# A change to a kernel

A Trainium2 kernel in Tile for eight cores. Each change is traced through the code before it is run; then its result is given, and at the end why.

## The inputs

From the reference program:

~~~python
kernel_name = 'mk_vit_tower_cls_d1_tok_img1024_r4_0a2d14'
~~~

The reference program's inputs, by name, type and shape, before any split over the cores:

~~~text
x: bfloat16 [64, 3, 96, 96]
cls_tok: bfloat16 [1, 1, 256]
L0_tok_W: bfloat16 [256, 768]
L0_tok_b: bfloat16 [256]
L0_attn_W_key: bfloat16 [256, 256]
L0_attn_W_query: bfloat16 [256, 256]
L0_attn_W_value: bfloat16 [256, 256]
L0_attn_W_proj: bfloat16 [256, 256]
L0_ffn_weight: bfloat16 [256, 256]
L0_ffn_bias: bfloat16 [256]
~~~

## The kernel

This version passes the check below.

~~~python
import ml_dtypes
import numpy as np
from concourse import bass_isa
import concourse.tile as tile
from concourse import mybir
from concourse import replica_groups as rg
F32 = mybir.dt.float32
BF16 = mybir.dt.bfloat16
OP = mybir.AluOpType
ACT = mybir.ActivationFunctionType
AX = mybir.AxisListType
REDMAX = bass_isa.ReduceOp.max
GROUPS = [list(range(8))]
T = 37
NT = 8 * T
H = NT // 2
U = 99
def input_shard_spec():
    return {"x": (("core_a", "core_b", "hbm"), None, None, None)}
def _consts():
    import jax.numpy as jnp
    d = 128
    w = jnp.power(10000.0 * jnp.ones(d, dtype=jnp.float32), 2.0 * jnp.arange(d, dtype=jnp.float32) / d)
    pos = np.asarray(jnp.stack([jnp.sin(w), jnp.cos(w)], axis=1).reshape(-1), dtype=np.float32)
    pos = np.concatenate([pos - pos.mean(), pos.mean(keepdims=True)])
    hi = pos.astype(ml_dtypes.bfloat16)
    lo = (pos - hi.astype(np.float32)).astype(ml_dtypes.bfloat16)
    cls = (np.arange(NT) % T) == 0
    ind = np.stack([~cls / 256.0, cls / 256.0, ~cls * 1.0, ~cls * 1.0]).astype(ml_dtypes.bfloat16)
    return np.stack([hi, lo]), ind
def _peer(arm):
    me = arm.logical
    root = rg.logical_to_physical_core_id(me - me % 8, arm.node_id_4)
    peer = rg.CoreAddress.from_physical(root)
    mask = rg.get_dma_mask_from_physical(arm.pa.phys, root)
    return peer.pnc, peer.rid, mask
def kernel(tc: tile.TileContext, ins: dict, outs: list) -> None:
    nc = tc.nc
    cpos, cind = _consts()
    cdram = (nc.inline_tensor(cpos, name="kpos"), nc.inline_tensor(cind, name="kind"))
    with tc.sbuf_pool(name="sb", bufs=1) as sb, tc.psum_pool(name="ps", bufs=1) as pool:
        n = [0]
        def ps(shape, dt, name, bank):
            n[0] += 1
            return pool.tile(shape, dt, name=f"{name}_{n[0]}", tag=f"{name}_{n[0]}", offset=2048 * bank)
        every = sb.tile([128, 32], F32, name="every")
        G = sb.tile([U, 7, 3, 256], BF16, name="G")
        every2 = sb.tile([128, 24], F32, name="every2")
        G2 = sb.tile([U, 8, 768], BF16, name="G2")
        with tc.collective(replica_groups=GROUPS, shared_outs=[every[:], G[:], every2[:], G2[:]], sems=6) as cc:
            with tc.manual_schedule():
                _main(tc, nc, ins, outs[0], cdram, sb, ps, every, G, every2, G2, cc)
def _main(tc, nc, ins, out, cdram, sb, ps, every, G, every2, G2, cc):
    v, s, g, pe, sy = nc.vector, nc.scalar, nc.gpsimd, nc.tensor, nc.sync
    x = ins["x"]
    W = sb.tile([128, 2, 768], BF16, name="W")
    xs = sb.tile([96, 3, 768], BF16, name="xs")
    def load_x(eng, c):
        eng.dma_start(out=xs[:, c, :], in_=x[:, c, :, :].rearrange("n h w -> n (h w)").rearrange("n (k f) -> n k f", f=768))
    wn = {}
    def load_w(eng, name):
        t = sb.tile([128, 2, 256], BF16, name="n_" + name)
        eng.dma_start(out=t[:], in_=ins[name][:, :].rearrange("(h p) c -> p h c", p=128))
        wn[name] = t
    s.preload_act_table_set("natural_log_exp_and_others")
    sy.dma_start(out=W[:], in_=ins["L0_tok_W"][:, :].rearrange("(h p) d -> p h d", p=128))
    load_x(s, 0)
    load_x(sy, 1)
    load_x(s, 2)
    load_w(sy, "L0_attn_W_key")
    ind = sb.tile([4, NT], BF16, name="ind")
    crow = sb.tile([4, 257], BF16, name="crow")
    s.dma_start(out=crow[2:4], in_=cdram[0][:, :])
    s.dma_start(out=ind[:], in_=cdram[1][:, :])
    load_w(s, "L0_attn_W_query")
    load_w(sy, "L0_attn_W_value")
    load_w(sy, "L0_attn_W_proj")
    load_w(sy, "L0_ffn_weight")
    warm = sb.tile([128, 512], BF16, name="warm")
    v.memset(warm[:], 0.0)
    identf = sb.tile([128, 128], F32, name="identf")
    v.memset(identf[:], 0.0)
    rb = sb.tile([2, 256], BF16, name="rb")
    fb = sb.tile([1, 256], BF16, name="fb")
    g.dma_start(out=rb[0:1], in_=ins["L0_tok_b"][:].rearrange("(o c) -> o c", o=1))
    g.dma_start(out=rb[1:2], in_=ins["cls_tok"][0, :, :])
    g.affine_select(out=identf[:], in_=identf[:], pattern=[[1, 128]], compare_op=OP.not_equal, fill=1.0, base=0, channel_multiplier=-1)
    g.dma_start(out=fb[:], in_=ins["L0_ffn_bias"][:].rearrange("(o c) -> o c", o=1))
    pwarm = ps([128, 512], F32, "pwarm", 7)
    for _ in range(7):
        pe.matmul(pwarm[:], warm[:, 0:128], warm[:], start=True, stop=True)
    cmat = sb.tile([128, 2, 256], BF16, name="cmat")
    v.memset(cmat[:], -1.0 / 256.0)
    ones = sb.tile([128, 128], BF16, name="ones")
    v.memset(ones[:], 1.0 / 256.0)
    ident = sb.tile([128, 128], BF16, name="ident")
    v.tensor_copy(out=ident[:], in_=identf[:])
    for kt in range(2):
        v.tensor_scalar(out=cmat[:, kt, kt * 128 : kt * 128 + 128], in0=identf[:], scalar1=-1.0 / 256.0, scalar2=None, op0=OP.add)
    par = sb.tile([128, 2], F32, name="par")
    for r in range(2):
        v.tensor_reduce(out=par[:, r : r + 1], in_=identf[:].rearrange("p (h r d) -> p r h d", r=2, d=16)[:, r], axis=AX.XY, op=OP.add)
    ones1 = sb.tile([1, 128], BF16, name="ones1")
    epsc = sb.tile([128, 1], F32, name="epsc")
    sel = sb.tile([64, 2, 64], BF16, name="sel")
    mrow = sb.tile([64, 8, T], BF16, name="mrow")
    onesblk = sb.tile([128, 32], BF16, name="onesblk")
    vblk = sb.tile([128, 8, 8, 32], BF16, name="vblk")
    dT = sb.tile([128, 2, 300], BF16, name="dT")
    sq = sb.tile([128, 2, NT], BF16, name="sq")
    xn = [sb.tile([128, 2, H + 27], BF16, name=f"xn{i}") for i in range(2)]
    km = [sb.tile([128, 2, 4, 2, 64], BF16, name=f"km{i}") for i in range(2)]
    qT = [sb.tile([128, 2, H], BF16, name=f"qT{i}") for i in range(2)]
    OT = sb.tile([128, 300, 2], BF16, name="OT")
    mean = sb.tile([1, 300], BF16, name="mean")
    xq = sb.tile([128, 3, 2, 100], BF16, name="xq")
    am = sb.tile([128, 4], F32, name="am")
    wa0 = sb.tile([128, 1], F32, name="wa0")
    wa = sb.tile([128, 4], F32, name="wa")
    g.memset(epsc[:], 1e-5)
    g.memset(ones1[:], 1.0)
    g.memset(mrow[:], 0.0)
    g.affine_select(out=mrow[:], in_=mrow[:], pattern=[[0, 8], [1, T]], compare_op=OP.is_ge, fill=-1e30, base=0, channel_multiplier=-1)
    def pool_rest():
        g.partition_all_reduce(wa[:, 0:1], wa0[:], channels=128, reduce_op=REDMAX)
        for r in range(2):
            g.tensor_copy(out=sel[:, r, :], in_=identf[0:64, 0:64])
        for i in range(2):
            g.memset(xn[i][:, :, H:], 0.0)
            g.memset(km[i][:].rearrange("p h n r k -> p (h n r) k")[:, :, T:64], 0.0)
        g.memset(dT[:, :, NT:], 0.0)
        g.memset(OT[:, NT:], 0.0)
        g.memset(mean[:, NT:], 0.0)
        g.memset(am[:], 1e-12)
        g.memset(onesblk[:], 0.0)
        g.memset(onesblk[0:64, 0:16], 256.0)
        g.memset(onesblk[64:128, 16:32], 256.0)
        g.memset(vblk[:], 0.0)
    xr = sb.tile([96, 3, 6, 128], BF16, name="xr")
    xT = sb.tile([128, 3, 6, 96], BF16, name="xT")
    wT = sb.tile([128, 6, 256], BF16, name="wT")
    Wv = W[:].rearrange("p h (a k c) -> p h c a k", a=2, c=3)
    def copy(eng, dst, src):
        eng.copy(out=dst, in_=src) if eng is s else eng.tensor_copy(out=dst, in_=src)
    def reorder(c):
        v.tensor_copy(
            out=xr[:, c].rearrange("p w (h q) -> p w h q", h=8),
            in_=xs[:, c, :].rearrange("p (h w q) -> p w h q", h=8, w=6),
        )
    def xprep(c, eng):
        px = ps([128, 6, 96], BF16, "px", 4 + c)
        for w in range(6):
            pe.transpose(out=px[:, w, :], in_=xr[:, c, w], identity=ident[0:96, 0:96])
        copy(eng, xT[:, c], px[:])
    wpm = sb.tile([128, 8], BF16, name="wpm")
    nm = sb.tile([128, 6], F32, name="nm")
    def wmeans():
        p = ps([128, 6], F32, "pcw", 0)
        for q in range(6):
            for kt in range(2):
                pe.matmul(p[:, q : q + 1], Wv[:, kt, q // 2, q % 2, :], ones[:, 0:1], start=(kt == 0), stop=(kt == 1))
        return p
    pws = {}
    def wprep(c):
        pw = ps([128, 2, 256], BF16, "pw", 1 + c)
        for a in range(2):
            for kt in range(2):
                pe.transpose(out=pw[:, a, kt * 128 : kt * 128 + 128], in_=Wv[:, kt, c, a, :], identity=ident[:])
        pws[c] = pw
    def wcopy(c):
        for a in range(2):
            q = 2 * c + a
            s.activation(out=wT[:, q, :], in_=pws[c][:, a], func=ACT.Identity, bias=nm[:, q : q + 1])
    def tpose(t, name, bank):
        p = ps([128, 2, 256], BF16, "p_" + name, bank)
        for kt in range(2):
            for hf in range(2):
                pe.transpose(out=p[:, kt, hf * 128 : hf * 128 + 128], in_=t[:, hf, kt * 128 : kt * 128 + 128], identity=ident[:])
        return p
    def wtile(name):
        return sb.tile([128, 2, 256], BF16, name="t_" + name)
    def scale_of(a):
        v.reciprocal(out=a[:, 1:2], in_=a[:, 0:1])
        v.tensor_scalar(out=a[:, 2:3], in0=a[:, 1:2], scalar1=448.0 * 2**20, scalar2=448.0 * 2**20, op0=OP.mult, op1=OP.min)
    wkT, wqT, wvT, wfT, wpc = wtile("wk"), wtile("wq"), wtile("wv"), wtile("wf"), wtile("wpc")
    wn_f = wn["L0_ffn_weight"]
    msum = sb.tile([2, 1], F32, name="msum")
    def patch(c, dst, lhs, nh):
        for a in range(2):
            q = 2 * c + a
            rhs = xT[:, c].rearrange("p w (nh a) -> p a nh w", a=2)[:, a, nh]
            for k, (d, l) in enumerate(zip(dst, lhs(q))):
                pe.matmul(d, l, rhs, start=(q == 0 and k == 0), stop=False, skip_group_check=True)
    def inner(p):
        return p.rearrange("p (n t) -> p n t", t=T)[:, :, 1:T]
    pcw = wmeans()
    reorder(0)
    wprep(0)
    v.tensor_scalar(out=nm[:], in0=pcw[:], scalar1=-1.0, scalar2=None, op0=OP.mult)
    v.tensor_copy(out=wpm[:, 2:8], in_=pcw[:])
    wcopy(0)
    reorder(1)
    reorder(2)
    xprep(0, v)
    wprep(1)
    wcopy(1)
    xprep(1, v)
    wprep(2)
    wcopy(2)
    v.tensor_reduce(out=msum[:], in_=rb[:], axis=AX.X, op=OP.add)
    xprep(2, v)
    v.tensor_scalar(out=crow[0:2, 0:256], in0=rb[:], scalar1=256.0, scalar2=msum[:], op0=OP.mult, op1=OP.subtract)
    v.tensor_copy(out=crow[0:2, 256:257], in_=msum[:])
    v.tensor_reduce(out=wa0[:], in_=wn_f[:], axis=AX.XY, op=OP.max, apply_absolute_value=True)
    pool_rest()
    wp = wn["L0_attn_W_proj"]
    cut = (slice(0, H), slice(H, NT))
    rs = sb.tile([128, NT], F32, name="rs")
    pd = [ps([128, 2, 256], F32, "pd", i) for i in range(2)]
    def patch_d(c, i):
        dst = [inner(pd[i][:, hf, 0:H]) for hf in range(2)]
        patch(c, dst, lambda q: [wT[:, q, hf * 128 : hf * 128 + 128] for hf in range(2)], slice(24 * i, 24 * i + 24))
    def rows(dst, lhs, c):
        m = c.stop - c.start
        pe.matmul(inner(dst[:, 0:m]), lhs, inner(ind[:, c]), start=False, stop=True, skip_group_check=True)
        pe.matmul(dst[:, 0:m:T], lhs, ind[:, c.start : c.stop : T], start=False, stop=True, skip_group_check=True)
    def rows_d(i):
        for hf in range(2):
            rows(pd[i][:, hf], crow[:, hf * 128 : hf * 128 + 128], cut[i])
    pvar = {}
    def square1(i):
        s.activation(out=sq[:, :, cut[i]], in_=pd[i][:, :, 0:H], func=ACT.Square)
    def variance(i, bank):
        pvar[i] = ps([128, 512], F32, "pvar", bank)
        for kt in range(2):
            pe.matmul(pvar[i][:, 0:H], ones[:], sq[:, kt, cut[i]], start=(kt == 0), stop=(kt == 1))
    def rstd(i):
        s.activation(out=rs[:, cut[i]], in_=pvar[i][:, 0:H], func=ACT.Ln, bias=epsc[:])
        s.activation(out=rs[:, cut[i]], in_=rs[:, cut[i]], func=ACT.Exp, scale=-0.5)
    def rowsave(i):
        v.tensor_copy(out=dT[:, :, cut[i]], in_=pd[i][:, :, 0:H])
    def normal(i):
        c = cut[i]
        v.tensor_tensor(out=xn[i][:, :, 0:H], in0=dT[:, :, c], in1=rs[:, c].rearrange("p (o c) -> p o c", o=1).to_broadcast([128, 2, H]), op=OP.mult)
    def qk(w, i, name, bank):
        p = ps([128, 2, H], F32, name, bank)
        for hf in range(2):
            for kt in range(2):
                pe.matmul(p[:, hf, :], w[:, kt, hf * 128 : hf * 128 + 128], xn[i][:, kt, 0:H], start=(kt == 0), stop=(kt == 1))
        return p
    def kevac(p, i, r, eng):
        src = p[:].rearrange("p h (n t) -> p h n t", t=T)
        dst = km[i][:, :, :, r, 0:T]
        m = par[:, r : r + 1]
        if eng is s:
            s.activation(out=dst, in_=src, func=ACT.Copy, scale=m)
        else:
            v.tensor_scalar(out=dst, in0=src, scalar1=m, scalar2=None, op0=OP.mult)
    def qevac(p, i):
        v.tensor_copy(out=qT[i][:], in_=p[:])
    pv = {}
    def vmat(i, b0, b1):
        for r, b in enumerate((b0, b1)):
            pv[i, r] = ps([128, 4, 128], F32, "pv", b)
        for n in range(4):
            for kt in range(2):
                for r in range(2):
                    pe.matmul(pv[i, r][64 * r : 64 * r + 64, n, :], xn[i][:, kt, n * T : n * T + 64], wvT[:, kt].rearrange("p (h r d) -> p r h d", r=2, d=16)[:, r], start=(kt == 0), stop=(kt == 1))
    def vevac(i, r, eng):
        rows = slice(64 * r, 64 * r + 64)
        dst = vblk[rows, 4 * i : 4 * i + 4, :, 16 * r : 16 * r + 16].rearrange("p n h d -> p (n h) d")
        copy(eng, dst, pv[i, r][rows].rearrange("p n (h d) -> p (n h) d", d=16))
    E = [[sb.tile([128, 4, 2, 2, T], BF16, name=f"E{i}{b}") for b in range(2)] for i in range(2)]
    rec = sb.tile([128, 2, 4, 2, T], F32, name="rec")
    pS, pD, pO = {}, {}, {}
    span = sb.tile([128, 8], F32, name="span")
    def masks(i, b, bank):
        pS[i, b] = ps([128, 2, 512], F32, "pS", bank)
        for j in range(2):
            pe.matmul(pS[i, b][:, j, 0:NT], sel[:].rearrange("p a k -> p (a k)"), mrow[:].rearrange("p a q -> p (a q)"), start=True, stop=False, skip_group_check=True)
    def scores(i, b):
        for n in range(4):
            for hf in range(2):
                for j in range(2):
                    r = slice(32 * (2 * b + j), 32 * (2 * b + j) + 32)
                    pe.matmul(
                        pS[i, b][:, j, (n * 2 + hf) * T : (n * 2 + hf) * T + T],
                        km[i][r, hf, n].rearrange("p r k -> p (r k)"), qT[i][r, hf, n * T : n * T + T],
                        start=False, stop=True, skip_group_check=True,
                    )
    def exps(i, b):
        s.activation(
            out=E[i][b][:].rearrange("p n j h q -> p j n (h q)"),
            in_=pS[i, b][:, :, 0:NT].rearrange("p j (n c) -> p j n c", n=4), func=ACT.Exp, scale=1.0 / 1024.0,
            accum_out=span[:, 2 * i + b : 2 * i + b + 1],
        )
    def denominators(i):
        for j in range(4):
            pe.matmul(pD[i][32 * j : 32 * j + 32, 0:NT], onesblk[:], E[i][j // 2][:, :, j % 2].rearrange("p n h q -> p n (h q)"), start=True, stop=True)
    def values(i):
        for n in range(4):
            for hf in range(2):
                for j in range(4):
                    pe.matmul(
                        pO[i][32 * j : 32 * j + 32, (n * 2 + hf) * T : (n * 2 + hf) * T + T],
                        vblk[:, 4 * i + n, 4 * hf + j, :], E[i][j // 2][:, n, j % 2, hf, :], start=True, stop=True,
                    )
    def rlog(i):
        s.activation(out=rec[:, i].rearrange("p n h q -> p (n h q)"), in_=pD[i][:, 0:NT], func=ACT.Ln)
    def rexp(i):
        r = rec[:, i].rearrange("p n h q -> p (n h q)")
        s.activation(out=r, in_=r, func=ACT.Exp, scale=-1.0, accum_out=span[:, 4 + i : 5 + i])
    def normalise(i):
        v.tensor_tensor(
            out=OT[:, i * H : i * H + H, :].rearrange("p (n q) h -> p n h q", q=T),
            in0=pO[i][:, 0:NT].rearrange("p (n h q) -> p n h q", n=4, h=2), in1=rec[:, i], op=OP.mult,
        )
    R4, GRID = 1.0 + 2.0**-20, 1.5 * 2**14
    wq8 = sb.tile([128, 2, 256], BF16, name="wq8")
    wb = sb.tile([128, 2, 256], F32, name="wb")
    wr = sb.tile([128, 2, 256], F32, name="wr")
    tok = [slice(u * U, u * U + U) for u in range(3)]
    pd2 = [None] * 3
    def carry(u, bank):
        pd2[u] = ps([U, 512], F32, "pd2", bank)
        for kt in range(2):
            pe.matmul(pd2[u][:, 0:256], dT[:, kt, tok[u]], cmat[:, kt, :], start=(kt == 0), stop=False)
    for c in range(3):
        patch_d(c, 0)
    rows_d(0)
    square1(0)
    pwk = tpose(wn["L0_attn_W_key"], "wk", 2)
    copy(v, wkT[:], pwk[:])
    patch_d(0, 1)
    patch_d(1, 1)
    variance(0, 5)
    rowsave(0)
    rstd(0)
    patch_d(2, 1)
    rows_d(1)
    square1(1)
    pwq = tpose(wn["L0_attn_W_query"], "wq", 3)
    pfb = ps([128, 4], F32, "pfb", 6)
    for kt in range(2):
        for hf in range(2):
            pe.matmul(pfb[:, kt : kt + 1], wp[:, hf, kt * 128 : kt * 128 + 128], ones[:, 0:1], start=(hf == 0), stop=(hf == 1))
    copy(s, wpm[:, 0:2], pfb[:, 0:2])
    variance(1, 7)
    copy(v, wqT[:], pwq[:])
    normal(0)
    rstd(1)
    rowsave(1)
    pkA = qk(wkT, 0, "pk", 2)
    pqA = qk(wqT, 0, "pq", 3)
    kevac(pkA, 0, 1, v)
    kevac(pkA, 0, 0, s)
    normal(1)
    qevac(pqA, 0)
    masks(0, 0, 6)
    pwv = tpose(wn["L0_attn_W_value"], "wv", 4)
    copy(s, wvT[:], pwv[:])
    pkB = qk(wkT, 1, "pk", 0)
    pqB = qk(wqT, 1, "pq", 1)
    kevac(pkB, 1, 0, v)
    scores(0, 0)
    exps(0, 0)
    masks(0, 1, 4)
    scores(0, 1)
    kevac(pkB, 1, 1, v)
    qevac(pqB, 1)
    exps(0, 1)
    masks(1, 0, 2)
    scores(1, 0)
    exps(1, 0)
    vmat(0, 0, 1)
    vevac(0, 0, v)
    vevac(0, 1, v)
    masks(1, 1, 6)
    scores(1, 1)
    exps(1, 1)
    pD[0] = ps([128, 512], F32, "pD", 2)
    denominators(0)
    vmat(1, 4, 5)
    vevac(1, 0, v)
    rlog(0)
    pD[1] = ps([128, 512], F32, "pD", 3)
    denominators(1)
    rlog(1)
    rexp(0)
    rexp(1)
    pO[0] = ps([128, 512], F32, "pO", 6)
    values(0)
    vevac(1, 1, v)
    pc = ps([128, 2, 256], F32, "pc", 2)
    for kt in range(2):
        for hf in range(2):
            pe.matmul(pc[:, kt, :], wp[:, hf, kt * 128 : kt * 128 + 128], cmat[:, hf, :], start=(hf == 0), stop=(hf == 1))
    carry(0, 0)
    carry(1, 1)
    pO[1] = ps([128, 512], F32, "pO", 7)
    values(1)
    carry(2, 4)
    copy(s, wpc[:], pc[:])
    normalise(0)
    normalise(1)
    v.tensor_scalar(out=wa[:, 0:1], in0=wa[:, 0:1], scalar1=1e-12, scalar2=None, op0=OP.max)
    scale_of(wa)
    pwf = tpose(wn_f, "wf", 2)
    ssq = sb.tile([U, 3], F32, name="ssq")
    junk = sb.tile([U, 256], BF16, name="junk")
    def project(u):
        for kt in range(2):
            pe.matmul(pd2[u][:, 0:256], OT[:, tok[u], kt], wpc[:, kt, :], start=False, stop=(kt == 1))
    def square(u):
        s.activation(out=junk[:], in_=pd2[u][:, 0:256], func=ACT.Square, accum_out=ssq[:, u : u + 1])
    def peak(u):
        v.tensor_reduce(out=am[0:U, u : u + 1], in_=pd2[u][:, 0:256], axis=AX.X, op=OP.max, apply_absolute_value=True)
    for u in range(3):
        project(u)
        square(u)
        peak(u)
    v.tensor_reduce(out=span[:, 6:7], in_=span[:, 0:6], axis=AX.X, op=OP.add)
    v.tensor_scalar(out=am[:, 3:4], in0=span[:, 6:7], scalar1=1e26, scalar2=0.5, op0=OP.is_lt, op1=OP.is_lt)
    r2 = sb.tile([U, 3], F32, name="r2")
    s.activation(out=r2[:], in_=ssq[:], func=ACT.Ln, scale=1.0 / 256.0, bias=epsc[0:U])
    s.activation(out=r2[:], in_=r2[:], func=ACT.Exp, scale=-0.5)
    v.tensor_tensor(out=am[0:U, 0:3], in0=am[0:U, 0:3], in1=r2[:], op=OP.mult)
    mine = sb.tile([128, 4], F32, name="mine")
    g.partition_all_reduce(mine[:], am[:], channels=128, reduce_op=REDMAX)
    inc = cc.remote_dma_broadcast_einops(every[:], mine[:], remote_sem=cc.sems[0], repeat="R p f -> S p (R f)")
    cc.wait_inc(cc.sems[0], inc, acquire=[every[:]])
    xh = sb.tile([U, 3, 256], BF16, name="xh")
    pxh = ps([128, 2, 512], BF16, "pxh", 3)
    s.activation(out=wb[:], in_=pwf[:], func=ACT.Copy, scale=wa[:, 2:3])
    v.reciprocal(out=wa[:, 3:4], in_=wa[:, 2:3])
    v.scalar_tensor_tensor(out=wr[:], in0=wb[:], scalar=R4, in1=wb[:], op0=OP.mult, op1=OP.subtract)
    v.tensor_scalar(out=wq8[:], in0=wr[:], scalar1=GRID, scalar2=GRID, op0=OP.add, op1=OP.subtract)
    pm = ps([1, 512], F32, "pm", 5)
    for c in range(3):
        patch(c, [inner(pm[:, 0:NT])], lambda q: [wpm[:, 2 + q : 3 + q]], slice(0, 48))
    rows(pm, crow[:, 256:257], slice(0, NT))
    copy(v, mean[:, 0:NT], pm[:, 0:NT])
    fbb = sb.tile([U, 256], F32, name="fbb")
    pfb2 = ps([U, 256], F32, "pfb2", 2)
    pe.matmul(pfb2[:], ones1[:, 0:U], fb[:], start=True, stop=True)
    copy(s, fbb[:], pfb2[:])
    pmc = ps([U, 4], F32, "pmc", 6)
    mc = sb.tile([U, 4], F32, name="mc")
    for u in range(3):
        s.activation(out=xh[:, u], in_=pd2[u][:, 0:256], func=ACT.Copy, scale=r2[:, u : u + 1])
        for hf in range(2):
            pe.transpose(out=pxh[:, hf, u * 100 : u * 100 + U], in_=xh[:, u, hf * 128 : hf * 128 + 128], identity=ident[0:U, 0:U])
        if u == 0:
            for t in range(3):
                pe.matmul(pmc[:, t : t + 1], mean[:, tok[t]], ones1[:, 0:1], start=True, stop=False)
                for kt in range(2):
                    pe.matmul(pmc[:, t : t + 1], OT[:, tok[t], kt], wpm[:, kt : kt + 1], start=False, stop=(kt == 1))
    copy(s, mc[:, 0:3], pmc[:, 0:3])
    v.tensor_scalar(out=wa[:, 3:4], in0=wa[:, 3:4], scalar1=2.0**40, scalar2=None, op0=OP.mult)
    hb = [sb.tile([U, 256], F32, name=f"hb{u}") for u in range(3)]
    def residual(u):
        v.scalar_tensor_tensor(out=hb[u][:], in0=pd2[u][:, 0:256], scalar=mc[:, u : u + 1], in1=fbb[:], op0=OP.add, op1=OP.add)
    residual(0)
    residual(2)
    xa = sb.tile([128, 4], F32, name="xa")
    v.tensor_reduce(out=xa[:, 0:1], in_=every[:].rearrange("p (r f) -> p r f", f=4)[:, :, 0:3], axis=AX.XY, op=OP.max)
    scale_of(xa)
    residual(1)
    v.reciprocal(out=xa[:, 3:4], in_=xa[:, 2:3])
    qb = sb.tile([128, 3, 2, 100], F32, name="qb")
    qr = sb.tile([128, 3, 2, 100], F32, name="qr")
    deq = sb.tile([128, 1], F32, name="deq")
    ob = sb.tile([U, 3, 256], BF16, name="ob")
    pF = []
    for u in range(3):
        s.activation(out=qb[:, u, :, 0:U], in_=pxh[:, :, u * 100 : u * 100 + U], func=ACT.Copy, scale=xa[:, 2:3])
    for u in range(3):
        v.scalar_tensor_tensor(out=qr[:, u, :, 0:U], in0=qb[:, u, :, 0:U], scalar=R4, in1=qb[:, u, :, 0:U], op0=OP.mult, op1=OP.subtract)
        v.tensor_scalar(out=xq[:, u, :, 0:U], in0=qr[:, u, :, 0:U], scalar1=GRID, scalar2=GRID, op0=OP.add, op1=OP.subtract)
        if u == 0:
            v.tensor_tensor(out=deq[:], in0=xa[:, 3:4], in1=wa[:, 3:4], op=OP.mult)
        pF.append(ps([U, 256], F32, "pF", (5, 6, 7)[u]))
        for kt in range(2):
            pe.matmul(pF[u][:], xq[:, u, kt, 0:U], wq8[:, kt, :], start=(kt == 0), stop=(kt == 1))
        if u:
            v.scalar_tensor_tensor(out=ob[:, u - 1], in0=pF[u - 1][:], scalar=deq[0:U], in1=hb[u - 1][:], op0=OP.mult, op1=OP.add)
    v.scalar_tensor_tensor(out=ob[:, 2], in0=pF[2][:], scalar=deq[0:U], in1=hb[2][:], op0=OP.mult, op1=OP.add)
    redo = sb.tile([128, 1], mybir.dt.int32, name="redo")
    v.tensor_reduce(out=redo[:], in_=every[:].rearrange("p (r f) -> p r f", f=4)[:, :, 3], axis=AX.X, op=OP.max)
    of = out[:, :, :].rearrange("n t c -> (n t) c")
    og = of.rearrange("(r t) c -> r t c", t=NT)
    for arm in tc.SwitchCoreId(engines=[mybir.EngineType.Pool, mybir.EngineType.SP, mybir.EngineType.Activation]):
        r = arm.logical % 8
        if r == 0:
            total = 0
            for k in range(1, 8):
                kp = rg.logical_to_physical_core_id(arm.logical + k, arm.node_id_4)
                total += bin(rg.get_dma_mask_from_physical(kp, arm.pa.phys)).count("1")
            def own(u):
                m = U if u < 2 else U - 1
                s.dma_start(out=of[u * U : u * U + m, :], in_=ob[0:m, u])
            def others(u):
                m = U if u < 2 else U - 1
                cc.wait_inc(cc.sems[1 + u], total, acquire=[G[:, :, u, :]])
                sy.dma_start(out=og[1:8, u * U : u * U + m, :].rearrange("r p c -> p r c"), in_=G[0:m, :, u, :])
            for u in range(3):
                own(u)
            for u in range(3):
                others(u)
        else:
            pnc, rid, mask = _peer(arm)
            for u in range(3):
                cc.remote_dma(G[:, r - 1, u], ob[:, u], remote_sem=cc.sems[1 + u], pid=pnc, routing_id=rid, dma_engine_mask=mask)
    flag = nc.values_load(redo[0:1, 0:1], skip_runtime_bounds_check_because="the flag is a maximum of zeros and ones")
    with tc.If(flag > 0):
        for n in range(8):
            i, m = n // 4, n % 4
            pz = ps([T, 4, 512], F32, "pz", 0)
            for hf in range(2):
                for j in range(4):
                    c = slice(128 * hf, 128 * hf + 128)
                    r = slice(32 * j, 32 * j + 32)
                    pe.matmul(pz[:, j, c], mrow[:, 0, :], sel[:].rearrange("p a k -> p (a k)"), start=True, stop=False, skip_group_check=True)
                    pe.matmul(pz[:, j, c], qT[i][r, hf, m * T : m * T + T], km[i][r, hf, m].rearrange("p r k -> p (r k)"), start=False, stop=True, skip_group_check=True)
            pz16 = pz[:, :, 0:256].rearrange("p j (g k) -> p j g k", k=64)
            mx = sb.tile([T, 4, 4], F32, name=f"mx{n}")
            sh = sb.tile([T, 4, 4, 64], F32, name=f"sh{n % 2}_{n}", tag=f"sh{n % 2}")
            eq = sb.tile([T, 8, 128], BF16, name=f"eq{n % 2}_{n}", tag=f"eq{n % 2}")
            v.tensor_reduce(out=mx[:], in_=pz16, axis=AX.X, op=OP.max)
            v.tensor_tensor(out=sh[:], in0=pz16, in1=mx[:].rearrange("p j (g o) -> p j g o", o=1).to_broadcast([T, 4, 4, 64]), op=OP.subtract)
            s.activation(out=eq[:].rearrange("p g k -> p (g k)"), in_=sh[:].rearrange("p j g k -> p (j g k)"), func=ACT.Exp, scale=1.0 / 1024.0)
            pt = ps([128, 8, T + 1], BF16, "pt", 4)
            for k in range(8):
                pe.transpose(out=pt[:, k, 0:T], in_=eq[:, k], identity=ident[0:T, 0:T])
            for b in range(2):
                v.tensor_copy(out=E[i][b][:, m], in_=pt[:].rearrange("p (b j h) q -> p b j h q", h=2, b=2)[:, b, :, :, 0:T])
        for i in range(2):
            pD[i] = ps([128, 512], F32, "pD", 3)
            denominators(i)
            rlog(i)
            rexp(i)
            pO[i] = ps([128, 512], F32, "pO", 4)
            values(i)
            normalise(i)
        for u in range(3):
            pd2[u] = ps([U, 512], F32, "pd2", 5 + u)
            for kt in range(2):
                pe.matmul(pd2[u][:, 0:256], dT[:, kt, tok[u]], cmat[:, kt, :], start=(kt == 0), stop=False)
            project(u)
            square(u)
            peak(u)
        s.activation(out=r2[:], in_=ssq[:], func=ACT.Ln, scale=1.0 / 256.0, bias=epsc[0:U])
        s.activation(out=r2[:], in_=r2[:], func=ACT.Exp, scale=-0.5)
        v.tensor_tensor(out=am[0:U, 0:3], in0=am[0:U, 0:3], in1=r2[:], op=OP.mult)
        mine2 = sb.tile([128, 3], F32, name="mine2")
        g.partition_all_reduce(mine2[:], am[:, 0:3], channels=128, reduce_op=REDMAX)
        inc = cc.remote_dma_broadcast_einops(every2[:], mine2[:], remote_sem=cc.sems[4], repeat="R p f -> S p (R f)")
        cc.wait_inc(cc.sems[4], inc, acquire=[every2[:]])
        v.tensor_reduce(out=xa[:, 0:1], in_=every2[:], axis=AX.X, op=OP.max)
        scale_of(xa)
        v.reciprocal(out=xa[:, 3:4], in_=xa[:, 2:3])
        v.tensor_tensor(out=deq[:], in0=xa[:, 3:4], in1=wa[:, 3:4], op=OP.mult)
        pmc = ps([U, 4], F32, "pmc", 0)
        for u in range(3):
            pe.matmul(pmc[:, u : u + 1], mean[:, tok[u]], ones1[:, 0:1], start=True, stop=False)
            for kt in range(2):
                pe.matmul(pmc[:, u : u + 1], OT[:, tok[u], kt], wpm[:, kt : kt + 1], start=False, stop=(kt == 1))
        copy(s, mc[:, 0:3], pmc[:, 0:3])
        for u in range(3):
            residual(u)
            s.activation(out=xh[:, u], in_=pd2[u][:, 0:256], func=ACT.Copy, scale=r2[:, u : u + 1])
            pxh = ps([128, 2, 100], BF16, "pxh", 1)
            for hf in range(2):
                pe.transpose(out=pxh[:, hf, 0:U], in_=xh[:, u, hf * 128 : hf * 128 + 128], identity=ident[0:U, 0:U])
            s.activation(out=qb[:, u, :, 0:U], in_=pxh[:, :, 0:U], func=ACT.Copy, scale=xa[:, 2:3])
            v.scalar_tensor_tensor(out=qr[:, u, :, 0:U], in0=qb[:, u, :, 0:U], scalar=R4, in1=qb[:, u, :, 0:U], op0=OP.mult, op1=OP.subtract)
            v.tensor_scalar(out=xq[:, u, :, 0:U], in0=qr[:, u, :, 0:U], scalar1=GRID, scalar2=GRID, op0=OP.add, op1=OP.subtract)
            pF[u] = ps([U, 256], F32, "pF", 2)
            for kt in range(2):
                pe.matmul(pF[u][:], xq[:, u, kt, 0:U], wq8[:, kt, :], start=(kt == 0), stop=(kt == 1))
            v.scalar_tensor_tensor(out=ob[:, u], in0=pF[u][:], scalar=deq[0:U], in1=hb[u][:], op0=OP.mult, op1=OP.add)
        inc = cc.remote_dma_broadcast_einops(G2[:], ob[:].rearrange("p u c -> p (u c)"), remote_sem=cc.sems[5], repeat="R p f -> S p R f")
        cc.wait_inc(cc.sems[5], inc, acquire=[G2[:]])
        for u in range(3):
            m = U if u < 2 else U - 1
            sy.dma_start(out=og[:, u * U : u * U + m, :].rearrange("r p c -> p r c"), in_=G2[0:m, :, u * 256 : u * 256 + 256])
~~~

## The check

Each version is built for the chip and then run in the instruction-level simulator with its race detector on. The run must end, and the outputs must be finite and agree with the reference within bounds. A version can fail by a data race, a semaphore race, a deadlock, NaN or inf, wrong values, a read of memory that it has not written, or a refusal by the build. The simulator fills memory that was never written with NaN and refuses most reads of bytes that still belong to an earlier tile. Tile gives a tile its slot at its first write; tiles of one tag take their slots in the order in which the code first writes them, while other ready work may be reordered; a deadlock over slots is found when the kernel is built. The race detector takes semaphore waits and drains, with what follows from them, as order. Queue order serves between TensorE's matmuls and transposes, except in the row-tile case below; on another engine it does not order a compute instruction's write after an earlier compute instruction's read, whatever the distance. It also counts as data races, when nothing orders them, two engines on one PSUM bank and 32-partition quadrant, reads included; two matmuls from different row tiles of one tiling mode into one bank and quadrant; and two Pool instructions in which different Q7 cores both read or both write the same 16 partitions, the cores being counted from each operand's start partition. A wait on an engine's compute instruction covers its earlier compute instructions. Most reads of SBUF or PSUM bytes last written under another tensor's name are refused, padding included.

## Change 1, to the kernel above

~~~diff
--- before.py
+++ after.py
@@ -1,3 +1,4 @@
+import contextlib
 import ml_dtypes
 import numpy as np
 from concourse import bass_isa
@@ -47,16 +48,19 @@
         G = sb.tile([U, 7, 3, 256], BF16, name="G")
         every2 = sb.tile([128, 24], F32, name="every2")
         G2 = sb.tile([U, 8, 768], BF16, name="G2")
-        with tc.collective(replica_groups=GROUPS, shared_outs=[every[:], G[:], every2[:], G2[:]], sems=6) as cc:
-            with tc.manual_schedule():
-                _main(tc, nc, ins, outs[0], cdram, sb, ps, every, G, every2, G2, cc)
-def _main(tc, nc, ins, out, cdram, sb, ps, every, G, every2, G2, cc):
+        with tc.manual_schedule(), contextlib.ExitStack() as stack:
+            def collective():
+                return stack.enter_context(tc.collective(replica_groups=GROUPS, shared_outs=[every[:], G[:], every2[:], G2[:]], sems=6))
+            _main(tc, nc, ins, outs[0], cdram, sb, ps, every, G, every2, G2, collective)
+def _main(tc, nc, ins, out, cdram, sb, ps, every, G, every2, G2, collective):
     v, s, g, pe, sy = nc.vector, nc.scalar, nc.gpsimd, nc.tensor, nc.sync
     x = ins["x"]
     W = sb.tile([128, 2, 768], BF16, name="W")
     xs = sb.tile([96, 3, 768], BF16, name="xs")
     def load_x(eng, c):
         eng.dma_start(out=xs[:, c, :], in_=x[:, c, :, :].rearrange("n h w -> n (h w)").rearrange("n (k f) -> n k f", f=768))
+    def wtile(name):
+        return sb.tile([128, 2, 256], BF16, name="t_" + name)
     wn = {}
     def load_w(eng, name):
         t = sb.tile([128, 2, 256], BF16, name="n_" + name)
@@ -67,13 +71,16 @@
     load_x(s, 0)
     load_x(sy, 1)
     load_x(s, 2)
-    load_w(sy, "L0_attn_W_key")
+    wkT, wqT, wvT = wtile("wk"), wtile("wq"), wtile("wv")
+    def load_t(eng, t, name):
+        eng.dma_start_transpose(out=t[:], in_=ins[name][:, :])
+    load_t(sy, wkT, "L0_attn_W_key")
+    load_t(sy, wqT, "L0_attn_W_query")
+    load_t(sy, wvT, "L0_attn_W_value")
     ind = sb.tile([4, NT], BF16, name="ind")
     crow = sb.tile([4, 257], BF16, name="crow")
     s.dma_start(out=crow[2:4], in_=cdram[0][:, :])
     s.dma_start(out=ind[:], in_=cdram[1][:, :])
-    load_w(s, "L0_attn_W_query")
-    load_w(sy, "L0_attn_W_value")
     load_w(sy, "L0_attn_W_proj")
     load_w(sy, "L0_ffn_weight")
     warm = sb.tile([128, 512], BF16, name="warm")
@@ -177,12 +184,10 @@
             for hf in range(2):
                 pe.transpose(out=p[:, kt, hf * 128 : hf * 128 + 128], in_=t[:, hf, kt * 128 : kt * 128 + 128], identity=ident[:])
         return p
-    def wtile(name):
-        return sb.tile([128, 2, 256], BF16, name="t_" + name)
     def scale_of(a):
         v.reciprocal(out=a[:, 1:2], in_=a[:, 0:1])
         v.tensor_scalar(out=a[:, 2:3], in0=a[:, 1:2], scalar1=448.0 * 2**20, scalar2=448.0 * 2**20, op0=OP.mult, op1=OP.min)
-    wkT, wqT, wvT, wfT, wpc = wtile("wk"), wtile("wq"), wtile("wv"), wtile("wf"), wtile("wpc")
+    wpc = wtile("wpc")
     wn_f = wn["L0_ffn_weight"]
     msum = sb.tile([2, 1], F32, name="msum")
     def patch(c, dst, lhs, nh):
@@ -213,6 +218,7 @@
     v.tensor_copy(out=crow[0:2, 256:257], in_=msum[:])
     v.tensor_reduce(out=wa0[:], in_=wn_f[:], axis=AX.XY, op=OP.max, apply_absolute_value=True)
     pool_rest()
+    cc = collective()
     wp = wn["L0_attn_W_proj"]
     cut = (slice(0, H), slice(H, NT))
     rs = sb.tile([128, NT], F32, name="rs")
@@ -329,8 +335,6 @@
         patch_d(c, 0)
     rows_d(0)
     square1(0)
-    pwk = tpose(wn["L0_attn_W_key"], "wk", 2)
-    copy(v, wkT[:], pwk[:])
     patch_d(0, 1)
     patch_d(1, 1)
     variance(0, 5)
@@ -339,14 +343,12 @@
     patch_d(2, 1)
     rows_d(1)
     square1(1)
-    pwq = tpose(wn["L0_attn_W_query"], "wq", 3)
     pfb = ps([128, 4], F32, "pfb", 6)
     for kt in range(2):
         for hf in range(2):
             pe.matmul(pfb[:, kt : kt + 1], wp[:, hf, kt * 128 : kt * 128 + 128], ones[:, 0:1], start=(hf == 0), stop=(hf == 1))
     copy(s, wpm[:, 0:2], pfb[:, 0:2])
     variance(1, 7)
-    copy(v, wqT[:], pwq[:])
     normal(0)
     rstd(1)
     rowsave(1)
@@ -357,8 +359,6 @@
     normal(1)
     qevac(pqA, 0)
     masks(0, 0, 6)
-    pwv = tpose(wn["L0_attn_W_value"], "wv", 4)
-    copy(s, wvT[:], pwv[:])
     pkB = qk(wkT, 1, "pk", 0)
     pqB = qk(wqT, 1, "pq", 1)
     kevac(pkB, 1, 0, v)
~~~

### Trace

1. The hunks, in order.
 - `import contextlib`: a Python import only.
 - `kernel`: `tc.collective(...)` leaves the outer `with`. It becomes a function that enters it on an `ExitStack` inside `tc.manual_schedule()`. It keeps the same four shared tiles and `sems=6`.
 - `_main`: takes `collective` in place of `cc`, and `wtile` moves up.
 - Loads: the loads of key, query and value into `n_...` tiles go. Three `dma_start_transpose` calls on `sy` write `t_wk`, `t_wq` and `t_wv`, each `[128, 2, 256]` BF16.
 - `wfT` goes, and `wpc` is made alone.
 - `cc = collective()` comes after `pool_rest()`.
 - Three `tpose` calls (banks 2, 3, 4) and three copies (two VectorE, one ScalarE) go.

2. Are all names bound before use? `wtile` is defined before `wkT, wqT, wvT = ...`, and `ins` is a parameter. `wpc = wtile("wpc")` precedes `copy(s, wpc[:], pc[:])`. `cc` is first used at `inc = cc.remote_dma_broadcast_einops(every[:], ...)`, far below `cc = collective()`. `wfT` had no reader: `pwf` is copied to `wb` directly. The remaining readers of `wn` are `wn["L0_ffn_weight"]` and `wn["L0_attn_W_proj"]`, and both `load_w` calls remain. No dangling name is left.

3. Is the DMA transpose legal here? The Trainium skill's DMA page asks for an HWDGE issuer, an SBUF destination, a 2-byte dtype, partitions a multiple of 16, and 32-byte alignment. `sy` is SP and the target is SBUF with 128 partitions. A row of 2·256 BF16 elements is 1024 bytes. The source dtype follows from the old `load_w(sy, "L0_attn_W_value")`, an SP copy into a BF16 tile: SP cannot cast, so DRAM holds 2-byte BF16. The query weight was loaded on `s`, and the same holds. The hardware limits are met. How the builder treats a 3-D output for a 2-D source is not printed.

4. Does the new layout equal the old? The old load gave `t[p, h, c] = W[128h+p, c]`. The old `tpose` wrote `p[:, kt, hf*128 : ...]` from `t[:, hf, kt*128 : ...]`, so `wkT[p, kt, 128hf+c] = W[128hf+c, 128kt+p]`.
 The transpose of `W` as a `[256, 256]` matrix has row `128kt+p` and column `j` equal to `W[j, 128kt+p]`. Splitting its 256 rows over a `[128, 2, 256]` tile with the block outside and the partition inside gives exactly `wkT[p, kt, j]`. First element: `(0,0,0)` is `W[0,0]`. Middle: `(5,1,130)` is `W[130,133]`. Last: `(127,1,255)` is `W[255,255]`.
 A split with the block inside the partition would scramble the contraction. However, the crossbar writes 128-column blocks to 128 partitions, so the first reading is the natural one. Which one the builder takes is not visible in the printed lines; this is a residual risk of wrong values. Under the first reading the bytes are identical to before, since transposing and copying BF16 lose nothing.

5. Who orders the readers after the DMA? `qk(wkT, 0, "pk", 2)`, `qk(wqT, ...)` and `vmat` read tiles written by one DMA each. The kernel holds no hand-written wait for any load, and `manual_schedule` fixes order while the dependency tracking supplies semaphores by tile. `load_w` into `n_...` followed by PE reads relied on that same tracking of a DMA write against a PE read. Every byte of `[128, 2, 256]` is written under its own name, with no padding, so no unwritten or foreign byte is read.

6. Can two transposing streams corrupt each other? All three calls use `sy`, one descriptor stream, and no other crossbar transpose exists: `pe.transpose` belongs to TensorE. The neighbours on `sy` and `s` are plain DMAs, which the DMA page allows beside a transpose. That danger is absent.

7. Can transposes meet remote writes? The debugging-hangs page warns that crossbar transposes in flight with remote writes, semaphore-only ones included, can hang the DMA rings if a cycle closes: each core must send and receive while it transposes. With the collective entered at the top, its ready signals could go out while transposes run.
 Here the collective is entered after all three transposes are traced, and Tile serializes transposes against remote-DMA sends. A fast core's ready signal may arrive at a slow core still transposing. For a cycle, though, each core must also be sending in that window, and a core whose sends wait for its own transposes sends nothing then. Whether the ready signal itself carries that wait is inside the builder and not printed. The later data sends need more: `every` depends on `mine`, which depends on `am`, `peak`, `project`, `pO` and thus on all three transposed weights. Those sends follow the transposes by data alone.

8. Does late entry break the collective? `every`, `G`, `every2` and `G2` are still created before it, and no line before `cc = collective()` touches them. Entry is unconditional on all eight cores. Signals are raised before any `wait_inc`, so no core waits for something behind its own wait. Exit order: `ExitStack` is the inner manager, so the collective closes before `manual_schedule`, after `_main` has traced everything. Previously the nesting was reversed; a builder objection to that is possible but no printed line shows one. The six semaphores keep their indices 0 to 5 and their single uses.

9. What did the removed PSUM tiles separate?
 - Bank 2: `pw` for `c=1` (read by `wcopy(1)` on ScalarE) is now followed directly by `pkA`.
 - Bank 3: `pw` for `c=2` is followed by `pqA`.
 - Bank 4: `px` for `c=0` (read by VectorE) is followed by `masks(0, 1, 4)`, which spans banks 4 and 5, with `px` for `c=1` and `pvar` in 5.

 Each new owner's first write depends on the earlier tile's readers through the slot release. Even by data, `pkA` needs `xn[0]`, which needs `pd` and thus `wT` from all of `wcopy`. `masks(0, 1, 4)` overlaps `px`, whose copies to `xT` precede every `patch`, and `pvar[0]`, whose `Ln` precedes `normal(0)`. PE order then carries these to the masks, since `pkA` waited for `xn[0]`. The banks stay ordered.

10. Do removed PE instructions leave row-tile neighbours in conflict? After `rows_d(0)` (4 rows, bank 0) comes `patch_d(0, 1)`, full height, bank 1. After `rows_d(1)` in bank 1 comes `pfb` in bank 6. Between `masks(0, 0, 6)` and `scores(0, 0)` stand `pkB` and `pqB`, full height, in banks 0 and 1. No new pair of row tiles shares a bank.

11. Space: three `n_` tiles and `wfT` go, and the `t_` tiles existed already, so SBUF use falls.

12. Weighing. No fault certain on every schedule was found. The riskiest new access is the read of `wkT` in `qk(wkT, 0, "pk", 2)`, closed by the tracked write in `eng.dma_start_transpose(out=t[:], in_=ins[name][:, :])` with the index map of step 4. The leftover risks are the builder's handling of the 3-D transpose output, then entry of the collective inside the manual schedule. The forecast is a pass.

Verdict before the run: it passes the check (chance of passing: 72 in 100).

### Result

The version passed the check.

## Why change 1 passed

A near version failed with a data race:

~~~text
   bass_rust.RaceCondition: Serialization hazard on a cycle of cores: each core sends the next a remote DMA, all can be in flight at once, and on each core one crossbar transpose can be in flight together with the DMA that arrives and the one it sends.
   core 0 > core 1: I-105 (complete once core 1's semaphore $255 >= 10); core 1's transpose I-119 (complete once core 1's semaphore $122 >= 16)
   core 1 > core 0: I-105 (complete once core 0's semaphore $255 >= 16); core 0's transpose I-119 (complete once core 0's semaphore $122 >= 16)
~~~

From that version to this one:

~~~diff
--- before.py
+++ after.py
@@ -1,2 +1,3 @@
+import contextlib
 import ml_dtypes
 import numpy as np
@@ -48,8 +49,9 @@
         every2 = sb.tile([128, 24], F32, name="every2")
         G2 = sb.tile([U, 8, 768], BF16, name="G2")
-        with tc.collective(replica_groups=GROUPS, shared_outs=[every[:], G[:], every2[:], G2[:]], sems=6) as cc:
-            with tc.manual_schedule():
-                _main(tc, nc, ins, outs[0], cdram, sb, ps, every, G, every2, G2, cc)
-def _main(tc, nc, ins, out, cdram, sb, ps, every, G, every2, G2, cc):
+        with tc.manual_schedule(), contextlib.ExitStack() as stack:
+            def collective():
+                return stack.enter_context(tc.collective(replica_groups=GROUPS, shared_outs=[every[:], G[:], every2[:], G2[:]], sems=6))
+            _main(tc, nc, ins, outs[0], cdram, sb, ps, every, G, every2, G2, collective)
+def _main(tc, nc, ins, out, cdram, sb, ps, every, G, every2, G2, collective):
     v, s, g, pe, sy = nc.vector, nc.scalar, nc.gpsimd, nc.tensor, nc.sync
     x = ins["x"]
@@ -217,4 +219,5 @@
     v.tensor_reduce(out=wa0[:], in_=wn_f[:], axis=AX.XY, op=OP.max, apply_absolute_value=True)
     pool_rest()
+    cc = collective()
     wp = wn["L0_attn_W_proj"]
     cut = (slice(0, H), slice(H, NT))
~~~

The likeliest break was the three transposes on `sy`: `load_t(sy, wkT, "L0_attn_W_key")`, then query and value. The debugging-hangs page says that crossbar transposes in flight with remote writes that close a cycle of cores, semaphore-only writes included, can hang every DMA ring.

What keeps them apart is the place of `cc = collective()`, after `pool_rest()`, instead of a collective entered around `_main`. The near version differs only there and has the outer `with tc.collective(...) as cc`. Its message names cores 0 and 1, each sending the other I-105 while transpose I-119 can be in flight on each. I-105 completes on semaphore $255, and I-119 has the higher number. So I-105 is likely a ready signal of the early entry rather than the broadcast of `mine`, which needs the attention result and so all three transposes.

With entry moved down, the ready signals are traced after the transposes; the pass shows that the detector finds no cycle left. Which wait holds those signals back is not printed.

The values agree too, so `dma_start_transpose` fills `[128, 2, 256]` with the block outside the partition, as `wkT[:, kt, ...]` reads it.

On a chip. No chip run of this version is shown, and a pass in the simulator leaves that open.

The trace in hindsight. The forecast was right. Step 7 decided it: it named early ready signals beside transposes, the cycle condition and the late entry, and saw that the `mine` broadcast follows the transposes by data. It left open whether the ready signal waits for the transposes, and rested there on the builder; the pass settles that the detector sees no cycle, not the mechanism. Step 4's doubt about the split of 256 rows is settled by the matching values, and the doubts in steps 3 and 8 about the 3-D output and the nesting by the build. Steps 4, 7 and 8 rested partly on unprinted builder behaviour. Step 12 named the read of `wkT` as the riskiest access and ranked the collective's entry below it; the near run shows the entry was the critical place. Step 7 is too narrow where it says that each core must send and receive while it transposes: that is the page's cycle of cores. Its cycle of SEngines, which step 7 leaves out, asks for transposes at only one SEngine, which must also receive a write into SBUF.

To carry over. When a change adds crossbar DMA transposes to a multi-core kernel, check where the collective is entered: its ready signals are remote writes too, and entered before the transposes they can close a cycle of cores with them.
